# A change to a kernel

A Trainium2 kernel in raw Bass. Each change is traced through the code before it is run; then its result is given, and at the end why.

## The inputs

From the reference program:

~~~python
kernel_name = 'mk_dlrm_tower_d1_rec_r8_8a80e6'
~~~

The reference program's inputs, by name, type and shape:

~~~text
r_bottom_output: float32 [2048, 128]
ids: int32 [2048, 26]
tbl_0: float32 [12500, 128]
tbl_1: float32 [125000, 128]
tbl_2: float32 [1250, 128]
tbl_3: float32 [12500, 128]
tbl_4: float32 [1250, 128]
tbl_5: float32 [12500, 128]
tbl_6: float32 [12500, 128]
tbl_7: float32 [1250, 128]
tbl_8: float32 [1250, 128]
tbl_9: float32 [1000, 128]
tbl_10: float32 [12500, 128]
tbl_11: float32 [12500, 128]
tbl_12: float32 [1250, 128]
tbl_13: float32 [1250, 128]
tbl_14: float32 [12500, 128]
tbl_15: float32 [1250, 128]
tbl_16: float32 [12500, 128]
tbl_17: float32 [1250, 128]
tbl_18: float32 [1250, 128]
tbl_19: float32 [1250, 128]
tbl_20: float32 [1250, 128]
tbl_21: float32 [1000, 128]
tbl_22: float32 [1000, 128]
tbl_23: float32 [1250, 128]
tbl_24: float32 [1000, 128]
tbl_25: float32 [1250, 128]
W_top1: float32 [479, 512]
b_top1: float32 [512]
W_top2: float32 [512, 256]
b_top2: float32 [256]
W_top3: float32 [256, 1]
~~~

## The kernel

This version passes the check below.

~~~python
import concourse.bass as bass
from concourse import mybir
from contextlib import ExitStack
import numpy as np
P = 128
BATCH = 2048
TABLES = 26
NF = TABLES + 1
TABLE_ROWS = [12500, 125000, 1250, 12500, 1250, 12500, 12500, 1250, 1250, 1000, 12500, 12500, 1250, 1250,
              12500, 1250, 12500, 1250, 1250, 1250, 1250, 1000, 1000, 1250, 1000, 1250]
H1, H2 = 512, 256
NT = BATCH // P
Q = 4
G = P // Q
FP = 32
HP = 125
HOT = [9, 2, 21, 4, 22, 7, 8, 24, 12, 13]
ODD_A, ODD_B = [2, 4, 8, 12], [2, 6, 10]
EVEN_A, EVEN_B = [0, 3, 7, 11, 14], [0, 2, 5, 9, 13]
STARTS = [ODD_A, ODD_A, ODD_B, ODD_B, EVEN_A, EVEN_A, EVEN_A, [0, 2, 6, 10, 14], EVEN_B, EVEN_B]
NHOT = len(HOT)
CUT = [TABLE_ROWS[t] // HP for t in HOT]
COLD = [t for t in range(TABLES) if t not in HOT]
NCOLD = len(COLD)
ORDER = [t + 1 for t in COLD] + [t + 1 for t in HOT] + [0]
BOT = NF - 1
GROUP = 4
NGROUP = NCOLD // GROUP
RING = 4
EXTRA = {0: 1, 1: 1, 14: 1, 15: 1}
GATHERS = [(t, g) for t in range(NT) for g in range(NGROUP + EXTRA.get(t, 0))]
ROWS_RING = 10
LOADED = [8, 9, 7, 4, 5, 6, 0, 1, 2, 3]
RAW_AT = ["E0", "E1", "E2", "W2", "GR", "HT", "W2", "W1", "H1", "W1"]
def blocks():
    out = []
    for n in range(NHOT):
        picked = [t for t in range(NT) if GROUP * EXTRA.get(t, 0) <= n]
        for s, e in zip(STARTS[n], STARTS[n][1:] + [NT]):
            tiles = sorted([t for t in picked if s <= t < e], key=lambda t: t % RING)
            out.append((n, s, tiles))
        assert sorted(t for b in out if b[0] == n for t in b[2]) == picked
    return out
FIRST = [(n, s, tiles) for n, s, tiles in blocks() if s == 0]
FIRST.sort(key=lambda b: LOADED.index(b[0]))
LATER = sorted([b for b in blocks() if b[1] > 0], key=lambda b: (b[1], LOADED.index(b[0])))
PICKS = FIRST + LATER
NPICK = len(PICKS)
FIRST_PICK = [next(p for p, b in enumerate(PICKS) if b[0] == n) for n in LOADED]
assert FIRST_PICK == sorted(FIRST_PICK)
CHUNKS = [[2 * c, 2 * c + 1] for c in range(7)] + [[14], [15]]
CHUNK_OF = {t: c for c, tiles in enumerate(CHUNKS) for t in tiles}
CN = 2 * P
LAST = len(CHUNKS) - 1
SHIFTS = 14
KI = NF // 3
K = KI * SHIFTS
def w1_rows():
    row = {}
    for i in range(NF):
        for j in range(i + 1, NF):
            row[(i, j)] = len(row)
    parts = [[-1] * P for _ in range(3)]
    for i in range(NF):
        for shift in range(1, SHIFTS + 1):
            a, b = (i, i + shift) if i + shift < NF else (i + 1, i + shift - NF)
            if a < NF and (i + shift < NF or shift < SHIFTS):
                parts[i // KI][i % KI * SHIFTS + shift - 1] = row[tuple(sorted((ORDER[a], ORDER[b])))]
    assert sorted(r for part in parts for r in part if r >= 0) == list(range(len(row)))
    return parts + [[len(row) + d for d in range(P)]]
def part(c):
    at = P if c == LAST else 0
    return (c - 1 if c == LAST else c) % 2, slice(at, at + P * len(CHUNKS[c]))
def columns_of(c):
    return [P * t + G * q + g for q in range(Q) for t in CHUNKS[c] for g in range(G)]
def dlrm_tower(nc, bottom, ids, hot_ids, tables, w1, b1, w2, b2, w3, scratch, out):
    F32 = mybir.dt.float32
    F32R = mybir.dt.float32r
    I32 = mybir.dt.int32
    U32 = mybir.dt.uint32
    ALU = mybir.AluOpType
    ACT = mybir.ActivationFunctionType
    with ExitStack() as ctx:
        def sb(name, shape, dt=F32):
            return ctx.enter_context(nc.sbuf_tensor(name, shape, dt))
        def psum(name, shape):
            return ctx.enter_context(nc.psum_tensor(name, shape, F32))
        def sem(name):
            return ctx.enter_context(nc.semaphore(name))
        idx_all = sb("idx_all", [P, len(GATHERS), GROUP], U32)
        rows = sb("rows", [P, ROWS_RING, GROUP, P])
        hot_hi = [sb(f"hot_hi_{n}", [HP, CUT[n], P], F32R) for n in range(NHOT)]
        hot_lo = [sb(f"hot_lo_{n}", [HP, CUT[n], P], F32R) for n in range(NHOT)]
        hot_idf = sb("hot_idf", [P, RING * P], F32R)
        onehot = sb("onehot", [HP, 3, 4, RING * P], F32R)
        rowid = {c: sb(f"rowid_{c}", [HP, c]) for c in sorted(set(CUT))}
        hotT = sb("hotT", [P, NHOT, RING * P + 4])
        embT = sb("embT", [P, P, FP])
        botT = sb("botT", [P, 2, CN])
        gram = sb("gram", [P, NF, 2 * G])
        zT = sb("zT", [P, 3, CN])
        h1T = sb("h1T", [P, H1 // P, CN])
        h2T = sb("h2T", [P, H2 // P, CN])
        ysb = sb("ysb", [P, 2, 2 * G])
        w1_sb = sb("w1_sb", [P, 4, H1])
        w2_sb = sb("w2_sb", [P, H1 // P, H2])
        w3_sb = sb("w3_sb", [P, H2 // P])
        b1_sb = sb("b1_sb", [P, H1 // P])
        b2_sb = sb("b2_sb", [P, H2 // P])
        ident = sb("ident", [P, P])
        identR = sb("identR", [P, P], F32R)
        emb_flat = embT[0:HP, :, :].rearrange("p b f -> p (b f)")
        RAW = {"E0": emb_flat[:, 0:1280], "E1": emb_flat[:, 1280:2560], "E2": emb_flat[:, 2560:3840],
               "W1": w1_sb[0:HP, :, :].rearrange("p c n -> p (c n)"),
               "W2": w2_sb[0:HP, :, :].rearrange("p c n -> p (c n)"),
               "H1": h1T[0:HP, :, :].rearrange("p c n -> p (c n)"),
               "GR": gram[0:HP, :, :].rearrange("p j g -> p (j g)"),
               "HT": hotT[0:HP, 0:GROUP, :].rearrange("p n b -> p (n b)")}
        raw = [RAW[RAW_AT[k]][:, 0:CUT[n] * P] for k, n in enumerate(LOADED)]
        hot_int = zT[0:NPICK, 0:2, :].rearrange("p c n -> p (c n)").bitcast(I32)
        featP = psum("featP", [P, 3, 512])
        idsP = psum("idsP", [P, 2, 512])
        workP = psum("workP", [P, 3, 512])
        ids_in = sem("ids_in")
        hot_ids_in = sem("hot_ids_in")
        table_in = [sem(f"table_in_{s}") for s in sorted(set(RAW_AT))]
        bottom_in = [sem(f"bottom_in_{b}") for b in range(2)]
        weights_in = sem("weights_in")
        ident_zero = sem("ident_zero")
        ident_ready = sem("ident_ready")
        rowid_ready = sem("rowid_ready")
        idf_zero = sem("idf_zero")
        consts_ready = sem("consts_ready")
        hi_ready = sem("hi_ready")
        hi_shown = sem("hi_shown")
        lo_ready = sem("lo_ready")
        rows_in = [sem(f"rows_in_{s}") for s in range(ROWS_RING)]
        spread_done = sem("spread_done")
        onehot_ready = sem("onehot_ready")
        onehot_used = sem("onehot_used")
        feat_full = sem("feat_full")
        feat_free = sem("feat_free")
        emb_staged = sem("emb_staged")
        work_full = sem("work_full")
        work_act = sem("work_act")
        work_dve = sem("work_dve")
        gram_out = sem("gram_out")
        z_in = [sem(f"z_in_{b}") for b in range(2)]
        y_stored = [sem(f"y_stored_{b}") for b in range(2)]
        def tower_steps(t):
            steps = []
            for c, tiles in enumerate(CHUNKS[:LAST - 2]):
                if t == tiles[-1] + 1:
                    steps += [("hidden1", c, 0)]
                if t == tiles[-1] + 2:
                    steps += [("hidden1", c, 1)] + ([("hidden2", c, 0), ("y", c, 0)] if c < LAST - 3 else [])
            return steps
        def turns(t):
            return [("turn", t, g) for g in range(NGROUP + EXTRA.get(t, 0))]
        def picks_from(t):
            return [("pick", p, 0) for p in range(NPICK) if PICKS[p][1] == t]
        def window(t):
            picks = [x for x in picks_from(t + 1) if t != 1 or x not in picks_from(2)[:2]]
            tower = tower_steps(t)
            late = [x for x in tower if x[0] == "y"]
            tower = [x for x in tower if x[0] != "y"]
            steps = []
            if t % 2 == 0:
                steps = picks + tower
            else:
                while picks or tower:
                    steps += picks[:1] + tower[:1]
                    picks, tower = picks[1:], tower[1:]
            steps, middle = steps[:-1], steps[-1:]
            rows = turns(t)
            if len(steps) == 2:
                return rows[:2] + steps[:1] + rows[2:] + steps[1:] + [("gram", t, 0)] + middle + [("gram", t, 1)] + late
            mixed = []
            while len(rows) > 2:
                mixed += rows[:1] + steps[:1]
                rows, steps = rows[1:], steps[1:]
            return mixed + rows + steps + [("gram", t, 0)] + middle + [("gram", t, 1)] + late
        def first_window():
            picks, rows = picks_from(0), turns(0)
            steps = []
            for k, x in enumerate(picks):
                steps += [x] + (rows[k // 2:k // 2 + 1] if k % 2 == 1 else [])
            first, second = picks_from(2)[:2]
            return steps + rows[len(picks) // 2:] + [("gram", 0, 0), first, ("gram", 0, 1), second]
        def last_windows():
            c = LAST - 3
            rows = turns(NT - 2)
            steps = rows[:2] + [("hidden2", c, 0)] + rows[2:] + [("gram", NT - 2, 0), ("y", c, 0), ("gram", NT - 2, 1)]
            rows = turns(NT - 1)
            steps += rows[:3] + [("hidden1", c + 1, 0)] + rows[3:] + [("hidden1", c + 1, 1)]
            steps += [("gram", NT - 1, 0), ("gram", NT - 1, 1)]
            steps += [("hidden2", c + 1, 0), ("hidden1", c + 2, 0), ("y", c + 1, 0), ("hidden1", c + 2, 1),
                      ("hidden2", c + 2, 0), ("y", c + 2, 0)]
            return steps + [("hidden1", LAST, 0), ("hidden1", LAST, 1), ("hidden2", LAST, 0), ("y", LAST, 0)]
        STEPS = first_window() + [x for t in range(1, NT - 2) for x in window(t)] + last_windows()
        STAGE_AFTER = {t: max([STEPS.index(("gram", t - 1, 1))] + [STEPS.index(("pick", p, 0)) for p in range(NPICK)
                                                                   if PICKS[p][1] <= t and t in PICKS[p][2]])
                       for t in range(1, NT)}
        FEAT = {x: k for k, x in enumerate(x for x in STEPS if x[0] in ("pick", "turn"))}
        WORK = {x: k for k, x in enumerate(x for x in STEPS if x[0] in ("gram", "hidden1", "hidden2", "y"))}
        ON_DVE = [x for x in WORK if x[0] == "hidden2" or x[0] in ("gram", "hidden1") and x[2] == 1
                  or x == ("hidden1", LAST - 2, 0)]
        ON_ACT = [x for x in WORK if x not in ON_DVE]
        PARTS = [[(0, 4), (4, 8)] if CUT[b[0]] == 8 else [(0, 4), (4, 7), (7, 10)] for b in PICKS]
        CHUNK = [(p, k) for p in range(NPICK) for k in range(len(PARTS[p]))]
        def feat_at(step):
            return FEAT[step] % 3
        def work_at(step):
            return WORK[step] % 3
        def wait_work_copied(eng, step):
            if step in ON_DVE:
                eng.wait_ge(work_dve, ON_DVE.index(step) + 1)
            else:
                eng.wait_ge(work_act, ON_ACT.index(step) + 1)
        block = ctx.enter_context(nc.Block())
        def write_products(eng, c, strips):
            n = G * len(CHUNKS[c])
            lines = scratch[c % 2, 0:(NF + 1) * NF * Q * n].rearrange("(i j q g) -> q i j g", j=NF, q=Q, g=n)
            for q in strips:
                eng.dma_start(lines[q], gram[32 * q:32 * q + NF + 1, :, 0:n]).then_inc(gram_out, 16)
        def read_pairs(eng, c, parts):
            n = G * len(CHUNKS[c])
            eng.wait_ge(gram_out, 16 * Q * (c + 1))
            for kt in parts:
                at = (kt * KI * (NF + 1) + 1) * Q * n
                src = scratch[c % 2, at:at + KI * (NF + 1) * Q * n].rearrange("(i s x) -> i s x", i=KI, x=Q * n)
                eng.dma_start(zT[0:K, kt, part(c)[1]], src[:, 0:SHIFTS, :]).then_inc(z_in[c % 2], 16)
        @block.sync
        def _(sp):
            sp.dma_start(idx_all[:], ids).then_inc(ids_in, 16)
            sp.dma_start(hot_int, hot_ids).then_inc(hot_ids_in, 16)
            def load_bottom(c):
                at = P * CHUNKS[c][0]
                sp.dma_start(botT[:, c % 2, :], bottom[:, at:at + CN]).then_inc(bottom_in[c % 2], 16)
            def load_table(k):
                n = LOADED[k]
                src = tables[HOT[n]].rearrange("(p c) d -> p (c d)", p=HP)
                for a, b in ((0, 112), (112, HP)):
                    sp.dma_start(raw[k][a:b, :], src[a:b, :]).then_inc(
                        table_in[sorted(set(RAW_AT)).index(RAW_AT[k])], 16)
            for k in range(NHOT):
                if RAW_AT[k] in RAW_AT[:k]:
                    sp.wait_ge(lo_ready, max(i for i in range(k) if RAW_AT[i] == RAW_AT[k]) + 1)
                load_table(k)
                if k == 4:
                    load_bottom(0)
            load_bottom(1)
            sp.wait_ge(lo_ready, NHOT)
            sp.dma_start(w1_sb[:], w1.rearrange("(c p) n -> p c n", p=P)).then_inc(weights_in, 16)
            sp.dma_start(w2_sb[:], w2.rearrange("(c p) n -> p c n", p=P)).then_inc(weights_in, 16)
            for dst, src in ((w3_sb, w3), (b1_sb, b1), (b2_sb, b2)):
                sp.dma_start(dst[:], src).then_inc(weights_in, 16)
            def regroup(c):
                shared = c == LAST
                for u in range(2):
                    wait_work_copied(sp, ("gram", CHUNKS[c][-1], u))
                write_products(sp, c, range(2) if shared else range(Q))
                if c > 0:
                    sp.wait_ge(work_full, WORK[("hidden1", c - 2 if shared else c - 1, 1)] + 1)
                read_pairs(sp, c, range(2) if shared else range(3))
            def store(c):
                n, at = len(CHUNKS[c]), P * CHUNKS[c][0]
                wait_work_copied(sp, ("y", c, 0))
                sp.dma_start(out[0:1, at:at + n * P].rearrange("o (r q g) -> (o q) r g", r=n, q=Q),
                             ysb[0:97:32, c % 2, 0:n * G].rearrange("q (r g) -> q r g", r=n)).then_inc(y_stored[c % 2], 16)
            for step in STEPS:
                kind, x, y = step
                if kind == "gram" and y == 1 and x == CHUNKS[CHUNK_OF[x]][-1]:
                    regroup(CHUNK_OF[x])
                elif kind == "hidden1" and y == 1 and x + 2 < LAST:
                    sp.wait_ge(work_full, WORK[step] + 1)
                    load_bottom(x + 2)
                elif kind == "y":
                    store(x)
            for b in range(2):
                sp.wait_ge(y_stored[b], 16 * len(CHUNKS[b::2]))
        @block.gpsimd
        def _(pool):
            nc.gpsimd.memset(ident[:], 0.0).then_inc(ident_zero, 1)
            pool.wait_ge(ident_zero, 1)
            nc.gpsimd.affine_select(out=ident[:], in_=ident[:], compare_op=ALU.not_equal, fill=1.0, base=0,
                                    pattern=[[-1, P]], channel_multiplier=1).then_inc(ident_ready, 1)
            for c in rowid:
                nc.gpsimd.iota(rowid[c][:], [[1, c]], base=0, channel_multiplier=c,
                               allow_small_or_imprecise_dtypes=True).then_inc(rowid_ready, 1)
            pool.wait_ge(ids_in, 16)
            for k, (t, g) in enumerate(GATHERS):
                slot = k % ROWS_RING
                if k >= ROWS_RING:
                    before = GATHERS[k - ROWS_RING]
                    pool.wait_ge(feat_full, FEAT[("turn", before[0], before[1])] + 1)
                for m in range(GROUP):
                    nc.gpsimd.indirect_dma_start(
                        rows[:, slot, m, :], None, tables[(COLD + HOT)[GROUP * g + m]],
                        bass.IndirectOffsetOnAxis(ap=idx_all[:, k, m:m + 1], axis=0),
                    ).then_inc(rows_in[slot], 16)
        def copy(eng, dst, src):
            return nc.vector.tensor_copy(dst, src) if eng is nc.vector else nc.scalar.copy(dst, src)
        def wait_onehot_used(eng, j):
            p, k = CHUNK[j]
            if k == len(PARTS[p]) - 1:
                eng.wait_ge(feat_full, FEAT[("pick", p, 0)] + 1)
            else:
                eng.wait_ge(onehot_used, sum(1 for a, b in CHUNK[:j + 1] if b < len(PARTS[a]) - 1))
        def copy_work(eng, step):
            kind, x, y = step
            b = work_at(step)
            if kind == "gram":
                at = G * CHUNKS[CHUNK_OF[x]].index(x) + (G // 2) * y
                return copy(eng, gram[:, :, at:at + G // 2],
                            workP[:, b, 0:(G // 2) * NF].rearrange("p (g j) -> p j g", j=NF))
            n = len(CHUNKS[x]) * P
            if kind == "y":
                return copy(eng, ysb[:, x % 2, 0:n // Q], workP[:, b, 0:n // Q])
            for k in range(2):
                o = 2 * y + k
                dst = (h1T if kind == "hidden1" else h2T)[:, o, 0:n]
                bias = (b1_sb if kind == "hidden1" else b2_sb)[:, o:o + 1]
                src = workP[:, b, k * CN:k * CN + n]
                if eng is nc.vector:
                    op = nc.vector.tensor_scalar(dst, src, bias, 0.0, ALU.add, ALU.max)
                else:
                    op = nc.scalar.activation(dst, src, ACT.Relu, bias=bias)
            return op
        def wait_before_copy(eng, step):
            kind, x, y = step
            eng.wait_ge(work_full, WORK[step] + 1)
            if kind == "gram":
                c = CHUNK_OF[x]
                if x == CHUNKS[c][0] and c > 0:
                    eng.wait_ge(gram_out, 16 * Q * c)
            elif kind == "y":
                if x >= 2:
                    eng.wait_ge(y_stored[x % 2], 16 * (x // 2))
            else:
                eng.wait_ge(weights_in, 16 * 5)
        @block.vector
        def _(dve):
            nc.vector.memset(hot_idf[:].bitcast(F32), 0.0).then_inc(idf_zero, 1)
            dve.wait_ge(ident_ready, 1)
            nc.vector.tensor_copy(identR[:], ident[:]).then_inc(consts_ready, 1)
            dve.wait_ge(hot_ids_in, 16)
            dve.wait_ge(idf_zero, 1)
            nc.vector.tensor_copy(hot_idf[0:NPICK, :], hot_int).then_inc(consts_ready, 1)
            dve.wait_ge(rowid_ready, len(rowid))
            def make_onehot(p):
                n, _, tiles = PICKS[p]
                cols = len(tiles) * P
                dve.wait_ge(spread_done, p + 1)
                for k, (lo, hi) in enumerate(PARTS[p]):
                    j = CHUNK.index((p, k))
                    if j >= 3:
                        wait_onehot_used(dve, j - 3)
                    nc.vector.tensor_tensor(
                        onehot[:, j % 3, 0:hi - lo, 0:cols],
                        idsP[0:HP, p % 2, 0:cols].unsqueeze(1).to_broadcast([HP, hi - lo, cols]),
                        rowid[CUT[n]][:, lo:hi].unsqueeze(2).to_broadcast([HP, hi - lo, cols]),
                        ALU.is_equal).then_inc(onehot_ready, 1)
            def make_lo(k):
                n = LOADED[k]
                if k < len(FIRST):
                    dve.wait_ge(hi_shown, k + 1)
                    hi = workP[0:HP, :, :].rearrange("p b n -> p (b n)")[:, 0:CUT[n] * P]
                else:
                    dve.wait_ge(hi_ready, k + 1)
                    hi = hot_hi[n][:].bitcast(F32).rearrange("p c d -> p (c d)")
                nc.vector.tensor_tensor(hot_lo[n][:].rearrange("p c d -> p (c d)"), raw[k], hi,
                                        ALU.subtract).then_inc(lo_ready, 1)
                if k == 2:
                    dve.wait_ge(lo_ready, 3)
                    nc.vector.memset(embT[:, :, NF:FP], 0.0).then_inc(consts_ready, 1)
            make_onehot(0)
            make_lo(0)
            for step in STEPS:
                kind, x, y = step
                if kind == "pick" and x + 1 in FIRST_PICK:
                    make_lo(FIRST_PICK.index(x + 1))
                if kind == "pick" and x + 1 < NPICK:
                    make_onehot(x + 1)
                elif step in ON_DVE:
                    wait_before_copy(dve, step)
                    copy_work(nc.vector, step).then_inc(work_dve, 1)
        @block.scalar
        def _(act):
            def make_hi(k):
                n = LOADED[k]
                s = sorted(set(RAW_AT)).index(RAW_AT[k])
                act.wait_ge(table_in[s], 32 * RAW_AT[:k + 1].count(RAW_AT[k]))
                nc.scalar.copy(hot_hi[n][:].rearrange("p c d -> p (c d)"), raw[k]).then_inc(hi_ready, 1)
                if k >= len(FIRST):
                    return
                act.wait_ge(hi_ready, k + 1)
                if k > 0:
                    act.wait_ge(lo_ready, k)
                nc.scalar.copy(workP[0:HP, :, :].rearrange("p b n -> p (b n)")[:, 0:CUT[n] * P],
                               hot_hi[n][:].bitcast(F32).rearrange("p c d -> p (c d)")).then_inc(hi_shown, 1)
            def copy_pick(p):
                n, begin, tiles = PICKS[p]
                step = ("pick", p, 0)
                if max(tiles) >= RING:
                    act.wait_ge(emb_staged, max(tiles) - RING + 1)
                act.wait_ge(feat_full, FEAT[step] + 1)
                a = 0
                while a < len(tiles):
                    b = a + 1
                    while b < len(tiles) and tiles[b] % RING == tiles[b - 1] % RING + 1:
                        b += 1
                    at = tiles[a] % RING * P
                    op = nc.scalar.copy(hotT[:, n, at:at + (b - a) * P], featP[:, feat_at(step), a * P:b * P])
                    a = b
                op.then_inc(feat_free, 1)
            def copy_turn(t, g):
                step = ("turn", t, g)
                act.wait_ge(feat_full, FEAT[step] + 1)
                nc.scalar.copy(embT[:, :, GROUP * g:GROUP * (g + 1)],
                               featP[:, feat_at(step), :].rearrange("p (f b) -> p b f", f=GROUP)
                               ).then_inc(feat_free, 1)
            def stage(t):
                c = CHUNK_OF[t]
                m = len(CHUNKS[c])
                act.wait_ge(feat_free, 1 + max(FEAT[("pick", p, 0)] for p in range(NPICK) if t in PICKS[p][2]))
                half, cols = part(c)
                act.wait_ge(bottom_in[half], 16 * ((c - (c == LAST)) // 2 + 1))
                if t > 0:
                    act.wait_ge(work_full, WORK[("gram", t - 1, 1)] + 1)
                at = t % RING * P
                for a in range(GROUP * EXTRA.get(t, 0), NHOT, GROUP):
                    b = min(a + GROUP, NHOT)
                    nc.scalar.copy(embT[:, :, NCOLD + a:NCOLD + b],
                                   hotT[:, a:b, at:at + P].rearrange("p f b -> p b f"))
                nc.scalar.copy(embT[:, :, BOT].rearrange("p (q g) -> p q g", q=Q),
                               botT[:, half, cols].rearrange("p (q r g) -> p q r g", q=Q, r=m)
                               [:, :, CHUNKS[c].index(t), :]).then_inc(emb_staged, 1)
            for k in range(2):
                make_hi(k)
            for step in STEPS:
                kind, x, y = step
                if kind == "pick":
                    if x + 2 in FIRST_PICK:
                        make_hi(FIRST_PICK.index(x + 2))
                    copy_pick(x)
                elif kind == "turn":
                    if x == y == 0:
                        act.wait_ge(lo_ready, 3)
                    copy_turn(x, y)
                elif step in ON_ACT:
                    wait_before_copy(act, step)
                    copy_work(nc.scalar, step).then_inc(work_act, 1)
                for t in range(1, NT):
                    if STEPS.index(step) == STAGE_AFTER[t]:
                        stage(t)
                if step == ("gram", NT - 1, 1):
                    for u in range(2):
                        wait_work_copied(act, ("gram", NT - 1, u))
                    write_products(act, LAST, range(2, Q))
                    act.wait_ge(work_full, WORK[("hidden1", LAST - 2, 1)] + 1)
                    read_pairs(act, LAST, range(2, 3))
                if step == ("pick", len(FIRST) - 1, 0):
                    stage(0)
        @block.tensor
        def _(pe):
            pe.wait_ge(ident_ready, 1)
            pe.wait_ge(consts_ready, 2)
            def spread_ids(p):
                if p >= 2:
                    pe.wait_ge(onehot_ready, sum(len(PARTS[a]) for a in range(p - 1)))
                cols = len(PICKS[p][2]) * P
                nc.tensor.matmul(idsP[:, p % 2, 0:cols], identR[:, p:p + 1].to_broadcast([P, P]),
                                 hot_idf[:, 0:cols],
                                 start=True, stop=True).then_inc(spread_done, 1)
            def wait_feat_free(step):
                if FEAT[step] >= 3:
                    pe.wait_ge(feat_free, FEAT[step] - 2)
            def wait_work_free(step):
                if WORK[step] >= 3:
                    for before, k in WORK.items():
                        if k == WORK[step] - 3:
                            wait_work_copied(pe, before)
            def pick(p):
                n, _, tiles = PICKS[p]
                step = ("pick", p, 0)
                wait_feat_free(step)
                if p in FIRST_PICK:
                    pe.wait_ge(lo_ready, LOADED.index(n) + 1)
                acc = featP[:, feat_at(step), 0:len(tiles) * P]
                for k, (lo, hi) in enumerate(PARTS[p]):
                    j = CHUNK.index((p, k))
                    pe.wait_ge(onehot_ready, j + 1)
                    for c in range(lo, hi):
                        columns = onehot[:, j % 3, c - lo, 0:len(tiles) * P]
                        nc.tensor.matmul(acc, hot_hi[n][:, c, :], columns, start=c == 0, stop=False)
                        last = nc.tensor.matmul(acc, hot_lo[n][:, c, :], columns, start=False, stop=c == CUT[n] - 1)
                        if c == CUT[n] - 1:
                            last.then_inc(feat_full, 1)
                        elif c == hi - 1:
                            last.then_inc(onehot_used, 1)
                if p + 2 < NPICK:
                    spread_ids(p + 2)
            def turn(t, g):
                step = ("turn", t, g)
                wait_feat_free(step)
                k = GATHERS.index((t, g))
                pe.wait_ge(rows_in[k % ROWS_RING], 16 * GROUP * (k // ROWS_RING + 1))
                for m in range(GROUP):
                    last = nc.tensor.transpose(featP[:, feat_at(step), m * P:(m + 1) * P],
                                               rows[:, k % ROWS_RING, m, :], ident[:])
                last.then_inc(feat_full, 1)
            def gram_unit(t, u):
                step = ("gram", t, u)
                wait_work_free(step)
                if u == 0:
                    if t == 0:
                        pe.wait_ge(consts_ready, 3)
                        pe.wait_ge(lo_ready, len(FIRST))
                    pe.wait_ge(feat_free, FEAT[("turn", t, NGROUP + EXTRA.get(t, 0) - 1)] + 1)
                    pe.wait_ge(emb_staged, t + 1)
                for m in range(G // 2):
                    for q in range(Q):
                        b = G * q + (G // 2) * u + m
                        last = nc.tensor.matmul(workP[32 * q:32 * q + 32, work_at(step), m * NF:(m + 1) * NF],
                                                embT[:, b, :], embT[:, b, 0:NF], start=True, stop=True)
                    if m == G // 2 - 1:
                        last.then_inc(work_full, 1)
            def hidden1(c, y):
                step = ("hidden1", c, y)
                n = len(CHUNKS[c]) * P
                half, cols = part(c)
                wait_work_free(step)
                if y == 0:
                    pe.wait_ge(weights_in, 16 * 5)
                    pe.wait_ge(bottom_in[half], 16 * ((c - (c == LAST)) // 2 + 1))
                for k in range(2):
                    col = slice((2 * y + k) * P, (2 * y + k + 1) * P)
                    acc = workP[:, work_at(step), k * CN:k * CN + n]
                    nc.tensor.matmul(acc, w1_sb[:, 3, col], botT[:, half, cols], start=True, stop=False)
                    if y == k == 0:
                        pe.wait_ge(z_in[c % 2], 16 * 3 * (c // 2 + 1))
                    for kt in range(3):
                        last = nc.tensor.matmul(acc, w1_sb[0:K, kt, col], zT[0:K, kt, cols],
                                                start=False, stop=kt == 2)
                        if k == 1 and kt == 2:
                            last.then_inc(work_full, 1)
            def hidden2(c):
                step = ("hidden2", c, 0)
                n = len(CHUNKS[c]) * P
                wait_work_free(step)
                wait_work_copied(pe, ("hidden1", c, 0))
                wait_work_copied(pe, ("hidden1", c, 1))
                for o in range(H2 // P):
                    acc = workP[:, work_at(step), o * CN:o * CN + n]
                    for k in range(H1 // P):
                        last = nc.tensor.matmul(acc, w2_sb[:, k, o * P:(o + 1) * P], h1T[:, k, 0:n],
                                                start=k == 0, stop=k == H1 // P - 1)
                        if o == H2 // P - 1 and k == H1 // P - 1:
                            last.then_inc(work_full, 1)
            def result(c):
                step = ("y", c, 0)
                m = len(CHUNKS[c]) * P // Q
                wait_work_free(step)
                wait_work_copied(pe, ("hidden2", c, 0))
                for q in range(Q):
                    for o in range(H2 // P):
                        last = nc.tensor.matmul(workP[32 * q:32 * q + 32, work_at(step), 0:m],
                                                w3_sb[:, o:o + 1].to_broadcast([P, 32]),
                                                h2T[:, o, q * m:(q + 1) * m], start=o == 0, stop=o == 1)
                last.then_inc(work_full, 1)
            for p in range(2):
                spread_ids(p)
            for step in STEPS:
                kind, x, y = step
                if kind == "pick":
                    pick(x)
                elif kind == "turn":
                    turn(x, y)
                elif kind == "gram":
                    gram_unit(x, y)
                elif kind == "hidden1":
                    hidden1(x, y)
                elif kind == "hidden2":
                    hidden2(x)
                else:
                    result(x)
def kernel(**inputs):
    import concourse.bacc as _bacc
    from concourse import mybir as _mybir
    from concourse.bass_utils import run_bass_kernel_spmd as _run
    nc = _bacc.Bacc("TRN2", target_bir_lowering=False, num_devices=1)
    arrays = {}
    def dram(name, a):
        a = np.ascontiguousarray(a)
        arrays[name] = a
        return nc.dram_tensor(name, a.shape, _mybir.dt.from_np(a.dtype), kind="ExternalInput").ap()
    def columns(name):
        return np.asarray(inputs[name]).reshape(-1, P).T
    w1 = np.asarray(inputs["W_top1"])
    zero = np.zeros((1, H1), w1.dtype)
    w1 = np.concatenate([w1[r:r + 1] if r >= 0 else zero for part in w1_rows() for r in part])
    all_ids = np.asarray(inputs["ids"])
    hot_ids = np.zeros((NPICK, RING * P), np.int32)
    for p, (n, _, tiles) in enumerate(PICKS):
        hot_ids[p, :P * len(tiles)] = np.concatenate([all_ids[P * t:P * (t + 1), HOT[n]] for t in tiles])
    gathered = np.stack([all_ids[P * t:P * (t + 1), [(COLD + HOT)[GROUP * g + m] for m in range(GROUP)]]
                         for t, g in GATHERS], axis=1)
    order = [b for c in range(len(CHUNKS)) for b in columns_of(c)]
    bottom = dram("bottom", np.asarray(inputs["r_bottom_output"])[order].T)
    ids = dram("ids", np.ascontiguousarray(gathered).view(np.uint32))
    hot = dram("hot_ids", hot_ids)
    tables = [dram(f"table_{t}", inputs[f"tbl_{t}"]) for t in range(TABLES)]
    w = [dram("w1", w1), dram("b1", columns("b_top1")), dram("w2", inputs["W_top2"]),
         dram("b2", columns("b_top2")), dram("w3", columns("W_top3"))]
    out = nc.dram_tensor("y", (1, BATCH), _mybir.dt.float32, kind="ExternalOutput").ap()
    scratch = nc.dram_tensor("scratch", (2, (NF + 1) * (NF + 1) * 2 * P), _mybir.dt.float32, kind="Internal").ap()
    dlrm_tower(nc, bottom, ids, hot, tables, *w, scratch, out)
    r = _run(nc, [arrays], core_ids=[0])
    return r.results[0]["y"].reshape(BATCH, 1)
~~~

## The check

Each version is built for the chip and then run in the instruction-level simulator with its race detector on. The run must end, and the outputs must be finite and agree with the reference within bounds. A version can fail by a data race, a semaphore race, a deadlock, NaN or inf, wrong values, a read of memory that it has not written, or a refusal by the build. The simulator fills memory that was never written with NaN and refuses most reads of bytes that still belong to an earlier tile.

## Change 1, to the kernel above

~~~diff
--- before.py
+++ after.py
@@ -14,8 +14,8 @@
 G = P // Q
 FP = 32
 HP = 125
-HOT = [9, 2, 21, 4, 22, 7, 8, 24, 12, 13]
-ODD_A, ODD_B = [2, 4, 8, 12], [2, 6, 10]
+HOT = [2, 4, 7, 8, 9, 21, 22, 24, 12, 13]
+ODD_A, ODD_B = [2, 6, 10], [2, 4, 8, 12]
 EVEN_A, EVEN_B = [0, 3, 7, 11, 14], [0, 2, 5, 9, 13]
 STARTS = [ODD_A, ODD_A, ODD_B, ODD_B, EVEN_A, EVEN_A, EVEN_A, [0, 2, 6, 10, 14], EVEN_B, EVEN_B]
 NHOT = len(HOT)
@@ -27,15 +27,19 @@
 GROUP = 4
 NGROUP = NCOLD // GROUP
 RING = 4
-EXTRA = {0: 1, 1: 1, 14: 1, 15: 1}
-GATHERS = [(t, g) for t in range(NT) for g in range(NGROUP + EXTRA.get(t, 0))]
+EXTRA = {0: 4, 1: 4, 14: 2, 15: 2}
+GATHERS = [(t, g) for t in range(NT) for g in range(NGROUP + (t in EXTRA))]
+WIDTH = [GROUP if g < NGROUP else EXTRA[t] for t, g in GATHERS]
 ROWS_RING = 10
-LOADED = [8, 9, 7, 4, 5, 6, 0, 1, 2, 3]
-RAW_AT = ["E0", "E1", "E2", "W2", "GR", "HT", "W2", "W1", "H1", "W1"]
+EARLY = 8
+SHOWN = 2
+AHEAD = [6, 7, 8]
+LOADED = [8, 9, 7, 4, 5, 6, 2, 3, 0, 1]
+RAW_AT = ["E0", "E1", "E2", "HD", "GR", "HT", "WA", "WB", "HD", "WA"]
 def blocks():
     out = []
     for n in range(NHOT):
-        picked = [t for t in range(NT) if GROUP * EXTRA.get(t, 0) <= n]
+        picked = [t for t in range(NT) if EXTRA.get(t, 0) <= n]
         for s, e in zip(STARTS[n], STARTS[n][1:] + [NT]):
             tiles = sorted([t for t in picked if s <= t < e], key=lambda t: t % RING)
             out.append((n, s, tiles))
@@ -46,6 +50,7 @@
 LATER = sorted([b for b in blocks() if b[1] > 0], key=lambda b: (b[1], LOADED.index(b[0])))
 PICKS = FIRST + LATER
 NPICK = len(PICKS)
+NFIRST = len(FIRST)
 FIRST_PICK = [next(p for p, b in enumerate(PICKS) if b[0] == n) for n in LOADED]
 assert FIRST_PICK == sorted(FIRST_PICK)
 CHUNKS = [[2 * c, 2 * c + 1] for c in range(7)] + [[14], [15]]
@@ -99,11 +104,12 @@
         botT = sb("botT", [P, 2, CN])
         gram = sb("gram", [P, NF, 2 * G])
         zT = sb("zT", [P, 3, CN])
-        h1T = sb("h1T", [P, H1 // P, CN])
-        h2T = sb("h2T", [P, H2 // P, CN])
+        hidden = sb("hidden", [P, (H1 + H2) // P, CN])
+        h1T, h2T = hidden[:, 0:H1 // P, :], hidden[:, H1 // P:, :]
         ysb = sb("ysb", [P, 2, 2 * G])
-        w1_sb = sb("w1_sb", [P, 4, H1])
-        w2_sb = sb("w2_sb", [P, H1 // P, H2])
+        weights = sb("weights", [P, 4 * H1 + H1 // P * H2])
+        w1_sb = weights[:, 0:4 * H1].rearrange("p (c n) -> p c n", n=H1)
+        w2_sb = weights[:, 4 * H1:].rearrange("p (c n) -> p c n", n=H2)
         w3_sb = sb("w3_sb", [P, H2 // P])
         b1_sb = sb("b1_sb", [P, H1 // P])
         b2_sb = sb("b2_sb", [P, H2 // P])
@@ -111,18 +117,17 @@
         identR = sb("identR", [P, P], F32R)
         emb_flat = embT[0:HP, :, :].rearrange("p b f -> p (b f)")
         RAW = {"E0": emb_flat[:, 0:1280], "E1": emb_flat[:, 1280:2560], "E2": emb_flat[:, 2560:3840],
-               "W1": w1_sb[0:HP, :, :].rearrange("p c n -> p (c n)"),
-               "W2": w2_sb[0:HP, :, :].rearrange("p c n -> p (c n)"),
-               "H1": h1T[0:HP, :, :].rearrange("p c n -> p (c n)"),
+               "WA": weights[0:HP, 0:1280], "WB": weights[0:HP, 1280:2560],
+               "HD": hidden[0:HP, :, :].rearrange("p c n -> p (c n)"),
                "GR": gram[0:HP, :, :].rearrange("p j g -> p (j g)"),
                "HT": hotT[0:HP, 0:GROUP, :].rearrange("p n b -> p (n b)")}
         raw = [RAW[RAW_AT[k]][:, 0:CUT[n] * P] for k, n in enumerate(LOADED)]
-        hot_int = zT[0:NPICK, 0:2, :].rearrange("p c n -> p (c n)").bitcast(I32)
+        hot_int = zT[:, 0:2, :].rearrange("p c n -> p (c n)").bitcast(I32)
         featP = psum("featP", [P, 3, 512])
         idsP = psum("idsP", [P, 2, 512])
         workP = psum("workP", [P, 3, 512])
-        ids_in = sem("ids_in")
-        hot_ids_in = sem("hot_ids_in")
+        ids_in = [sem(f"ids_in_{b}") for b in range(2)]
+        hot_ids_in = [sem(f"hot_ids_in_{b}") for b in range(2)]
         table_in = [sem(f"table_in_{s}") for s in sorted(set(RAW_AT))]
         bottom_in = [sem(f"bottom_in_{b}") for b in range(2)]
         weights_in = sem("weights_in")
@@ -156,7 +161,7 @@
                     steps += [("hidden1", c, 1)] + ([("hidden2", c, 0), ("y", c, 0)] if c < LAST - 3 else [])
             return steps
         def turns(t):
-            return [("turn", t, g) for g in range(NGROUP + EXTRA.get(t, 0))]
+            return [("turn", t, g) for g in range(NGROUP + (t in EXTRA))]
         def picks_from(t):
             return [("pick", p, 0) for p in range(NPICK) if PICKS[p][1] == t]
         def window(t):
@@ -182,11 +187,11 @@
             return mixed + rows + steps + [("gram", t, 0)] + middle + [("gram", t, 1)] + late
         def first_window():
             picks, rows = picks_from(0), turns(0)
-            steps = []
-            for k, x in enumerate(picks):
-                steps += [x] + (rows[k // 2:k // 2 + 1] if k % 2 == 1 else [])
             first, second = picks_from(2)[:2]
-            return steps + rows[len(picks) // 2:] + [("gram", 0, 0), first, ("gram", 0, 1), second]
+            steps = picks[:1]
+            for k in range(len(rows) - 1):
+                steps += [picks[k + 1], rows[k]]
+            return steps + rows[-1:] + picks[NFIRST - 1:] + [("gram", 0, 0), first, ("gram", 0, 1), second]
         def last_windows():
             c = LAST - 3
             rows = turns(NT - 2)
@@ -203,6 +208,7 @@
                        for t in range(1, NT)}
         FEAT = {x: k for k, x in enumerate(x for x in STEPS if x[0] in ("pick", "turn"))}
         WORK = {x: k for k, x in enumerate(x for x in STEPS if x[0] in ("gram", "hidden1", "hidden2", "y"))}
+        HI_AFTER = [("pick", NFIRST - 3, 0), ("turn", 0, NGROUP), ("pick", NFIRST - 1, 0)]
         ON_DVE = [x for x in WORK if x[0] == "hidden2" or x[0] in ("gram", "hidden1") and x[2] == 1
                   or x == ("hidden1", LAST - 2, 0)]
         ON_ACT = [x for x in WORK if x not in ON_DVE]
@@ -232,8 +238,8 @@
                 eng.dma_start(zT[0:K, kt, part(c)[1]], src[:, 0:SHIFTS, :]).then_inc(z_in[c % 2], 16)
         @block.sync
         def _(sp):
-            sp.dma_start(idx_all[:], ids).then_inc(ids_in, 16)
-            sp.dma_start(hot_int, hot_ids).then_inc(hot_ids_in, 16)
+            sp.dma_start(idx_all[:, 0:EARLY, :], ids[:, 0:EARLY, :]).then_inc(ids_in[0], 16)
+            sp.dma_start(hot_int[0:NFIRST, :], hot_ids[0:NFIRST, :]).then_inc(hot_ids_in[0], 16)
             def load_bottom(c):
                 at = P * CHUNKS[c][0]
                 sp.dma_start(botT[:, c % 2, :], bottom[:, at:at + CN]).then_inc(bottom_in[c % 2], 16)
@@ -247,12 +253,15 @@
                 if RAW_AT[k] in RAW_AT[:k]:
                     sp.wait_ge(lo_ready, max(i for i in range(k) if RAW_AT[i] == RAW_AT[k]) + 1)
                 load_table(k)
+                if k == 1:
+                    sp.dma_start(idx_all[:, EARLY:, :], ids[:, EARLY:, :]).then_inc(ids_in[1], 16)
+                    sp.dma_start(hot_int[64:64 + NPICK - NFIRST, :], hot_ids[NFIRST:, :]).then_inc(hot_ids_in[1], 16)
                 if k == 4:
                     load_bottom(0)
             load_bottom(1)
             sp.wait_ge(lo_ready, NHOT)
-            sp.dma_start(w1_sb[:], w1.rearrange("(c p) n -> p c n", p=P)).then_inc(weights_in, 16)
-            sp.dma_start(w2_sb[:], w2.rearrange("(c p) n -> p c n", p=P)).then_inc(weights_in, 16)
+            sp.dma_start(w1_sb, w1.rearrange("(c p) n -> p c n", p=P)).then_inc(weights_in, 16)
+            sp.dma_start(w2_sb, w2.rearrange("(c p) n -> p c n", p=P)).then_inc(weights_in, 16)
             for dst, src in ((w3_sb, w3), (b1_sb, b1), (b2_sb, b2)):
                 sp.dma_start(dst[:], src).then_inc(weights_in, 16)
             def regroup(c):
@@ -288,13 +297,15 @@
             for c in rowid:
                 nc.gpsimd.iota(rowid[c][:], [[1, c]], base=0, channel_multiplier=c,
                                allow_small_or_imprecise_dtypes=True).then_inc(rowid_ready, 1)
-            pool.wait_ge(ids_in, 16)
+            pool.wait_ge(ids_in[0], 16)
             for k, (t, g) in enumerate(GATHERS):
                 slot = k % ROWS_RING
+                if k == EARLY:
+                    pool.wait_ge(ids_in[1], 16)
                 if k >= ROWS_RING:
                     before = GATHERS[k - ROWS_RING]
                     pool.wait_ge(feat_full, FEAT[("turn", before[0], before[1])] + 1)
-                for m in range(GROUP):
+                for m in range(WIDTH[k]):
                     nc.gpsimd.indirect_dma_start(
                         rows[:, slot, m, :], None, tables[(COLD + HOT)[GROUP * g + m]],
                         bass.IndirectOffsetOnAxis(ap=idx_all[:, k, m:m + 1], axis=0),
@@ -344,9 +355,9 @@
             nc.vector.memset(hot_idf[:].bitcast(F32), 0.0).then_inc(idf_zero, 1)
             dve.wait_ge(ident_ready, 1)
             nc.vector.tensor_copy(identR[:], ident[:]).then_inc(consts_ready, 1)
-            dve.wait_ge(hot_ids_in, 16)
+            dve.wait_ge(hot_ids_in[0], 16)
             dve.wait_ge(idf_zero, 1)
-            nc.vector.tensor_copy(hot_idf[0:NPICK, :], hot_int).then_inc(consts_ready, 1)
+            nc.vector.tensor_copy(hot_idf[0:NFIRST, :], hot_int[0:NFIRST, :]).then_inc(consts_ready, 1)
             dve.wait_ge(rowid_ready, len(rowid))
             def make_onehot(p):
                 n, _, tiles = PICKS[p]
@@ -363,14 +374,18 @@
                         ALU.is_equal).then_inc(onehot_ready, 1)
             def make_lo(k):
                 n = LOADED[k]
-                if k < len(FIRST):
-                    dve.wait_ge(hi_shown, k + 1)
+                if SHOWN <= k < NFIRST:
+                    dve.wait_ge(hi_shown, k + 1 - SHOWN)
                     hi = workP[0:HP, :, :].rearrange("p b n -> p (b n)")[:, 0:CUT[n] * P]
                 else:
                     dve.wait_ge(hi_ready, k + 1)
                     hi = hot_hi[n][:].bitcast(F32).rearrange("p c d -> p (c d)")
                 nc.vector.tensor_tensor(hot_lo[n][:].rearrange("p c d -> p (c d)"), raw[k], hi,
                                         ALU.subtract).then_inc(lo_ready, 1)
+                if k == 1:
+                    dve.wait_ge(hot_ids_in[1], 16)
+                    later = slice(64, 64 + NPICK - NFIRST)
+                    nc.vector.tensor_copy(hot_idf[later, :], hot_int[later, :]).then_inc(consts_ready, 1)
                 if k == 2:
                     dve.wait_ge(lo_ready, 3)
                     nc.vector.memset(embT[:, :, NF:FP], 0.0).then_inc(consts_ready, 1)
@@ -378,10 +393,13 @@
             make_lo(0)
             for step in STEPS:
                 kind, x, y = step
-                if kind == "pick" and x + 1 in FIRST_PICK:
+                if kind == "pick" and x + 1 in FIRST_PICK and FIRST_PICK.index(x + 1) not in AHEAD:
                     make_lo(FIRST_PICK.index(x + 1))
                 if kind == "pick" and x + 1 < NPICK:
                     make_onehot(x + 1)
+                    if x + 1 == NFIRST:
+                        for k in AHEAD:
+                            make_lo(k)
                 elif step in ON_DVE:
                     wait_before_copy(dve, step)
                     copy_work(nc.vector, step).then_inc(work_dve, 1)
@@ -392,10 +410,10 @@
                 s = sorted(set(RAW_AT)).index(RAW_AT[k])
                 act.wait_ge(table_in[s], 32 * RAW_AT[:k + 1].count(RAW_AT[k]))
                 nc.scalar.copy(hot_hi[n][:].rearrange("p c d -> p (c d)"), raw[k]).then_inc(hi_ready, 1)
-                if k >= len(FIRST):
+                if not SHOWN <= k < NFIRST:
                     return
                 act.wait_ge(hi_ready, k + 1)
-                if k > 0:
+                if k > SHOWN:
                     act.wait_ge(lo_ready, k)
                 nc.scalar.copy(workP[0:HP, :, :].rearrange("p b n -> p (b n)")[:, 0:CUT[n] * P],
                                hot_hi[n][:].bitcast(F32).rearrange("p c d -> p (c d)")).then_inc(hi_shown, 1)
@@ -417,31 +435,41 @@
             def copy_turn(t, g):
                 step = ("turn", t, g)
                 act.wait_ge(feat_full, FEAT[step] + 1)
-                nc.scalar.copy(embT[:, :, GROUP * g:GROUP * (g + 1)],
-                               featP[:, feat_at(step), :].rearrange("p (f b) -> p b f", f=GROUP)
+                w = WIDTH[GATHERS.index((t, g))]
+                nc.scalar.copy(embT[:, :, GROUP * g:GROUP * g + w],
+                               featP[:, feat_at(step), 0:w * P].rearrange("p (f b) -> p b f", f=w)
                                ).then_inc(feat_free, 1)
-            def stage(t):
+            def stage_picked(t, a, b):
+                picked = [("pick", p, 0) for p in range(NPICK) if t in PICKS[p][2] and a <= PICKS[p][0] < b]
+                act.wait_ge(feat_free, 1 + max(FEAT[x] for x in picked))
+                at = t % RING * P
+                return nc.scalar.copy(embT[:, :, NCOLD + a:NCOLD + b],
+                                      hotT[:, a:b, at:at + P].rearrange("p f b -> p b f"))
+            def stage_bottom(t):
                 c = CHUNK_OF[t]
                 m = len(CHUNKS[c])
-                act.wait_ge(feat_free, 1 + max(FEAT[("pick", p, 0)] for p in range(NPICK) if t in PICKS[p][2]))
                 half, cols = part(c)
                 act.wait_ge(bottom_in[half], 16 * ((c - (c == LAST)) // 2 + 1))
                 if t > 0:
                     act.wait_ge(work_full, WORK[("gram", t - 1, 1)] + 1)
-                at = t % RING * P
-                for a in range(GROUP * EXTRA.get(t, 0), NHOT, GROUP):
-                    b = min(a + GROUP, NHOT)
-                    nc.scalar.copy(embT[:, :, NCOLD + a:NCOLD + b],
-                                   hotT[:, a:b, at:at + P].rearrange("p f b -> p b f"))
-                nc.scalar.copy(embT[:, :, BOT].rearrange("p (q g) -> p q g", q=Q),
-                               botT[:, half, cols].rearrange("p (q r g) -> p q r g", q=Q, r=m)
-                               [:, :, CHUNKS[c].index(t), :]).then_inc(emb_staged, 1)
+                return nc.scalar.copy(embT[:, :, BOT].rearrange("p (q g) -> p q g", q=Q),
+                                      botT[:, half, cols].rearrange("p (q r g) -> p q r g", q=Q, r=m)
+                                      [:, :, CHUNKS[c].index(t), :])
+            def stage(t):
+                if t == 0:
+                    stage_picked(0, 4, 8).then_inc(emb_staged, 1)
+                    return
+                stage_bottom(t)
+                first = EXTRA.get(t, 0)
+                for a in range(first, NHOT, GROUP):
+                    last = stage_picked(t, a, min(a + GROUP, NHOT))
+                last.then_inc(emb_staged, 1)
             for k in range(2):
                 make_hi(k)
             for step in STEPS:
                 kind, x, y = step
                 if kind == "pick":
-                    if x + 2 in FIRST_PICK:
+                    if x + 2 in FIRST_PICK and FIRST_PICK.index(x + 2) not in AHEAD:
                         make_hi(FIRST_PICK.index(x + 2))
                     copy_pick(x)
                 elif kind == "turn":
@@ -460,8 +488,14 @@
                     write_products(act, LAST, range(2, Q))
                     act.wait_ge(work_full, WORK[("hidden1", LAST - 2, 1)] + 1)
                     read_pairs(act, LAST, range(2, 3))
-                if step == ("pick", len(FIRST) - 1, 0):
+                if step == ("pick", NFIRST - 2, 0):
+                    act.wait_ge(lo_ready, 3)
+                    stage_picked(0, 8, NHOT)
+                    stage_bottom(0)
+                if step == ("pick", NFIRST - 1, 0):
                     stage(0)
+                if step in HI_AFTER:
+                    make_hi(AHEAD[HI_AFTER.index(step)])
         @block.tensor
         def _(pe):
             pe.wait_ge(ident_ready, 1)
@@ -470,8 +504,12 @@
                 if p >= 2:
                     pe.wait_ge(onehot_ready, sum(len(PARTS[a]) for a in range(p - 1)))
                 cols = len(PICKS[p][2]) * P
-                nc.tensor.matmul(idsP[:, p % 2, 0:cols], identR[:, p:p + 1].to_broadcast([P, P]),
-                                 hot_idf[:, 0:cols],
+                if p == NFIRST:
+                    pe.wait_ge(consts_ready, 3)
+                at = p if p < NFIRST else 64 + p - NFIRST
+                rows_of = NFIRST if p < NFIRST else P
+                nc.tensor.matmul(idsP[:, p % 2, 0:cols], identR[0:rows_of, at:at + 1].to_broadcast([rows_of, P]),
+                                 hot_idf[0:rows_of, 0:cols],
                                  start=True, stop=True).then_inc(spread_done, 1)
             def wait_feat_free(step):
                 if FEAT[step] >= 3:
@@ -505,8 +543,8 @@
                 step = ("turn", t, g)
                 wait_feat_free(step)
                 k = GATHERS.index((t, g))
-                pe.wait_ge(rows_in[k % ROWS_RING], 16 * GROUP * (k // ROWS_RING + 1))
-                for m in range(GROUP):
+                pe.wait_ge(rows_in[k % ROWS_RING], 16 * sum(WIDTH[k % ROWS_RING:k + 1:ROWS_RING]))
+                for m in range(WIDTH[k]):
                     last = nc.tensor.transpose(featP[:, feat_at(step), m * P:(m + 1) * P],
                                                rows[:, k % ROWS_RING, m, :], ident[:])
                 last.then_inc(feat_full, 1)
@@ -515,9 +553,9 @@
                 wait_work_free(step)
                 if u == 0:
                     if t == 0:
-                        pe.wait_ge(consts_ready, 3)
-                        pe.wait_ge(lo_ready, len(FIRST))
-                    pe.wait_ge(feat_free, FEAT[("turn", t, NGROUP + EXTRA.get(t, 0) - 1)] + 1)
+                        pe.wait_ge(consts_ready, 4)
+                        pe.wait_ge(lo_ready, NFIRST)
+                    pe.wait_ge(feat_free, FEAT[turns(t)[-1]] + 1)
                     pe.wait_ge(emb_staged, t + 1)
                 for m in range(G // 2):
                     for q in range(Q):
~~~

### Trace

1. Inventory, in diff order.
   - HOT reordered; ODD_A and ODD_B swapped; EXTRA now a width (4 or 2), with WIDTH per gather.
   - LOADED, RAW_AT, EARLY, SHOWN, AHEAD and NFIRST set.
   - h1T/h2T become views of `hidden`; w1_sb/w2_sb views of `weights`; new raw areas WA, WB, HD.
   - hot_int spans all 128 partitions; ids_in and hot_ids_in split in two.
   - first_window reordered; HI_AFTER added.
   - sync loads ids in halves; gpsimd issues WIDTH[k] gathers.
   - vector copies hot ids in two parts, moves make_lo 6 to 8; hi_shown only for k in 2..5.
   - scalar splits stage; make_hi 6 to 8 moved.
   - tensor: spread_ids uses 6 or 128 rows; rows_in sums widths; gram waits consts_ready 4.

2. Tables and blocks. CUT by n is 10,10,10,10,8,8,8,8,10,10. Starts: n0,n1 [2,6,10]; n2,n3 [2,4,8,12]. `EXTRA.get(t, 0) <= n` gives n0,n1 tiles 2..13, n2,n3 tiles 2..15, n4 up all. The last n0 block is 10..13, the last n2 block 12..15: at most four tiles, distinct modulo 4. Blocks: 3+3+4+4+15+5+10 = 44 = NPICK. FIRST holds n 8,9,7,4,5,6, so NFIRST = 6; start 2 gives picks 6..12 = n 8,9,7,2,3,0,1. FIRST_PICK = 0,1,2,3,4,5,9,10,11,12, sorted as asserted. Column order agrees: gather group 4 reads HOT[0..3] into columns 16..19, or HOT[0..1] into 16..17, and staging starts at NCOLD+4 or NCOLD+2.

3. Is each raw area big enough, and free when loaded? HD is 6*256 = 1536 for 1024 then 1280; WA and WB are 1280 each for 1280; GR has 1728 for 1024; HT's 1024 cover hotT rows n0 and n1 only (pitch 516, so n2 starts at 1032). The second HD load (k=8) waits lo_ready 4, the second WA load (k=9) lo_ready 7. lo(3) follows hi(3) through hi_shown, and lo(6) follows hi(6) through hi_ready, so both readers are finished. hotT n0 is first written by pick 11, whose matmuls wait lo_ready 9, beyond lo(5). Weights load after lo_ready 10, and hidden is written only after weights_in.

4. Gathers. EARLY 8 covers t0's five turns and three of t1; `if k == EARLY` waits ids_in[1] before index 8 is read. The slot wait, `16 * sum(WIDTH[k % ROWS_RING:k + 1:ROWS_RING])`, counts exactly the DMAs issued into that slot: slot 4 holds k=4 (width 4, so 64) and k=14 (128). Refill waits the turn ten back. Transposes and copies use only w rows, so unfilled row places are not read.

5. Hot ids. Rows 0..5 go to hot_idf[0:6], the other 38 to 64..101: start 64 with 38 partitions. The whole tile is memset first and idf_zero is waited. Can PE read rows 64 and up too early? Picks 0..5 read only rows 0..5; at p = 6, `pe.wait_ge(consts_ready, 3)`. Vector increments are identR, first copy, later copy (in make_lo(1)), embT memset (make_lo(2)), in that queue order; ScalarE and VectorE are strict FIFO by the Trainium skill's page on PSUM. So 3 means the later copy, and gram's 4 means the memset. The column chosen is 64+p-6, with zero elsewhere. hot_int in zT is overwritten only after gram copies, which follow consts_ready 4.

6. first_window yields p0 p1 T0 p2 T1 p3 T2 p4 T3 T4 p5 G00 p6 G01 p7. Scalar hi order: 0,1 before the steps; 2,3,4,5 at p0..p3; 6 after p3; 7 after T4; 8 after p5; 9 at p10. Vector lo order: 0; 1..5 at p0..p4; 6,7,8 after make_onehot(6); 9 at p11. Both counters climb in k order, so every threshold has its meaning.

7. Is there a cycle? hi(3) at p1 waits lo_ready 3; lo(2) waits hi_shown 1 (hi(2), at p0) and make_onehot(1), which needs PE pick 0 only. hi(4) at p2 waits lo(3), behind make_onehot(2), needing parts of pick 1. hi(5) at p3 waits lo(4), behind make_onehot(3), needing feat_full of pick 1 and the first part of pick 2; pick 2 (FEAT 3) needs feat_free 1, given by p0. make_onehot(6), j 14..16, needs pick 5's feat_full; pick 5 (FEAT 10) needs feat_free 8, p4's copy, which needs nothing later. lo(8) needs hi(8), after p5 on scalar; its table needs lo_ready 4. Pick 9 waits lo_ready 7, pick 12 lo_ready 10; hi(9) at p10 needs the k=9 load after lo(6). The chain ends everywhere.

8. workP as scratch: k=2 writes it first with no earlier user; k=3..5 wait lo_ready k, that is, the previous read. gram(0,0) waits lo_ready 6, so PE enters after lo(5). Two engines do not meet in a bank there. For k=0,1, lo reads hot_hi in SBUF after hi_ready 1 and 2.

9. embT over E0..E2: T0's copy waits lo_ready 3, as does staging after pick 4. Tile 0 columns: turns 0..19, stage_picked(0,4,8) 20..23, stage_picked(0,8,10) 24..25, bottom 26, memset 27..31. The emb_staged increment is on the last scalar copy, after the other two on the same FIFO queue; bottom_in[0] is waited. For t ≥ 1, stage_bottom comes first and waits work_full of gram(t-1,1), so the picked copies and turns behind it also wait. Window(1) runs r0 p8 r1 p9 r2 p10 r3 r4 p11, gram, p12, gram, so stage(2) finds its picks done.

10. Ring of hotT: pick 6 has tiles 2..4 and waits emb_staged 1, given at p5; pick 8 has tile 5 and waits 2, from stage(1) after G01, before window 1. A block starting at s with maximum s+3 needs staged tile s-1, done by the end of window s-2. No deadlock.

11. Builder matters: merged tiles keep the same bytes (1536 and 3072 words per partition); two semaphores are added; K=6 operands both start at partition 0. Slicing the views keeps the shapes the matmuls had.

12. Forecast: no fault was met. The riskiest new access is the late hot id copy against the spread matmuls; restricting to `hot_idf[0:rows_of` and the wait for consts_ready 3 close it. A pass is expected.

Verdict before the run: it passes the check (chance of passing: 88 in 100).

### Result

The version passed the check. It also gave the right result on a Trainium2 chip.

## Why change 1 passed

A near version failed with a data race:

~~~text
RaceCondition: Single-core race (core 0)
WRITE(hot_idf) without proper synchronization with prior op READ(hot_idf) which is PE instruction #2, but this WRITE is only synchronized with PE instructions through #1.
Prior Instruction I-2044 :  PE Matmult out=[dt.float32@idsP_set+512:[[1024, 128], [1, 256]]] in=[dt.float32r@hot_idf_set:[[512, 128], [1, 256]], dt.float32r@identR_set+1:[[128, 128], [0, 128]]] start_tensor_calc=True stop_tensor_calc=True tile_size=(128, 128) tile_position=(0, 0)  update:S[spread_done]++1
[cut]
~~~

From that version to this one:

~~~diff
--- before.py
+++ after.py
@@ -508,6 +508,7 @@
                     pe.wait_ge(consts_ready, 3)
                 at = p if p < NFIRST else 64 + p - NFIRST
-                nc.tensor.matmul(idsP[:, p % 2, 0:cols], identR[:, at:at + 1].to_broadcast([P, P]),
-                                 hot_idf[:, 0:cols],
+                rows_of = NFIRST if p < NFIRST else P
+                nc.tensor.matmul(idsP[:, p % 2, 0:cols], identR[0:rows_of, at:at + 1].to_broadcast([rows_of, P]),
+                                 hot_idf[0:rows_of, 0:cols],
                                  start=True, stop=True).then_inc(spread_done, 1)
             def wait_feat_free(step):
~~~

The place where this could most easily have broken is the late copy of the ids: `nc.vector.tensor_copy(hot_idf[later, :], hot_int[later, :])`, inside `make_lo(1)`, writes partitions 64 to 101 after PE has begun its spread matmuls.

Up to that copy, the only wait on PE in the vector queue is `dve.wait_ge(spread_done, p + 1)` with p = 0, from `make_onehot(0)`. The wait for 2 belongs to `make_onehot(1)`, which comes after `make_lo(1)`. So nothing orders the copy after `spread_ids(1)`.

The near version's matmul read `hot_idf[:, 0:cols]`. Its message shows this read: idsP_set+512, 128 partitions, 256 columns, so p = 1. It says the write is synchronized with PE only through #1, while the read is #2. The printed part of the message does not name the writing instruction, but it can only be the late copy: the memset and the first copy into `hot_idf` are done before `pe.wait_ge(consts_ready, 2)` lets PE read.

The rule, from the message, is that a write needs ordering with an earlier read of the same bytes. Here `rows_of = NFIRST if p < NFIRST else P` confines p = 0 to 5 to partitions 0 to 5, so the bytes are disjoint. From p = 6, all 128 are read after `pe.wait_ge(consts_ready, 3)`, which the late copy supplies.

The original kernel made one copy before `pe.wait_ge(consts_ready, 2)`, so no write followed a read.

The trace in hindsight. The forecast was right. Step 5 decided it: "Picks 0..5 read only rows 0..5", with the wait for `consts_ready` 3 at p = 6; step 12 then named this access and its closing line. Step 5 asked only whether PE could read too early; the near version's message concerns the other direction, a write after a read, and the same row limit closes it.

The recount agrees: 44 picks, NFIRST 6, 38 late rows at 64 to 101, slot 4 totals of 64 and 128, one-hot parts 14 to 16 for pick 6, FEAT 10 for pick 5.



The pass settles for the simulator the deadlock chain of step 7 and the reuse of raw areas in step 3; the chip run separately gave the right result.

To carry over. When a constant buffer's load is split so that a second part is written after matmuls have begun, check that the early matmuls' partition range leaves out the late rows, or that the late write waits for those reads. A zero in the stationary operand does not remove the read.
